# A change to a kernel

A Trainium2 kernel in Tile for eight cores. Each change is traced through the code before it is run; then its result is given, and at the end why.

## The inputs

From the reference program:

~~~python
kernel_name = 'mk_seq_postln_d1_jaxref_r4_66ff6c'
~~~

The reference program's inputs, by name, type and shape, before any split over the cores:

~~~text
L0_attn_hidden_states: bfloat16 [1, 2048, 512]
L0_attn_w_qa: bfloat16 [384, 512]
L0_attn_q_a_ln_w: bfloat16 [384]
L0_attn_w_qb: bfloat16 [3072, 384]
L0_attn_w_kva: bfloat16 [192, 512]
L0_attn_kv_a_ln_w: bfloat16 [128]
L0_attn_w_kvb: bfloat16 [4096, 128]
L0_attn_w_o: bfloat16 [512, 2048]
L0_ffn_weight: bfloat16 [512, 512]
L0_ffn_scale_weight: bfloat16 [512]
L0_ffn_bias: bfloat16 [512]
~~~

## The kernel

This version passes the check below. Lines that stand in the diff are not repeated here, as marked.

~~~python
import numpy as np
import concourse.bass as bass
from concourse import mybir
F32 = mybir.dt.float32
BF16 = mybir.dt.bfloat16
ACT = mybir.ActivationFunctionType
ALU = mybir.AluOpType
AX = mybir.AxisListType
GROUPS = [list(range(8))]
def input_shard_spec():
    return {}
def _tables():
    import ml_dtypes
    inv_freq = 1.0 / 10000.0 ** (np.arange(0, 64, 2, dtype=np.float32) / 64)
    t = np.arange(2048, dtype=np.float32)
    fr = np.outer(t, inv_freq.astype(np.float32)).astype(np.float32)
    cos, sin = np.cos(fr), np.sin(fr)
    ktab = np.concatenate([cos, sin], axis=1).reshape(8, 2, 128, 64).transpose(0, 2, 1, 3).reshape(8, 128, 128)
    qtab = np.zeros((8, 2, 128, 256), np.float32)
    for i in range(8):
        rows = np.arange(256) * 8 + i
        c, s = cos[rows].T, sin[rows].T
        qtab[i] = np.concatenate([c, c, c, c], axis=0), np.concatenate([s, s, s, s], axis=0)
    k = np.arange(128)[:, None]
    j = np.arange(16)[None, :]
    mask = np.stack([(k <= 8 * j + i) for i in range(8)]).astype(np.float32)
    cmn = np.eye(128).astype(ml_dtypes.bfloat16)
    rank = np.broadcast_to(np.arange(8, dtype=np.float32)[:, None, None], (8, 128, 16))
    percore = np.concatenate([ktab, mask, rank, qtab[:, 0], qtab[:, 1]], axis=2).astype(ml_dtypes.bfloat16)
# ... lines 30 to 36 stand in the diff
    x = ins["L0_attn_hidden_states"]
    w_qa, w_qb = ins["L0_attn_w_qa"], ins["L0_attn_w_qb"]
    w_kva, w_kvb, w_o = ins["L0_attn_w_kva"], ins["L0_attn_w_kvb"], ins["L0_attn_w_o"]
    q_ln, kv_ln = ins["L0_attn_q_a_ln_w"], ins["L0_attn_kv_a_ln_w"]
    f_w, f_s, f_b = ins["L0_ffn_weight"], ins["L0_ffn_scale_weight"], ins["L0_ffn_bias"]
    out = outs[0]
    FULL = 2048
    LMIN, LMAX = 2.0 ** -60, 2.0 ** 60
    SCALE = 192.0 ** -0.5
    with (
        tc.tile_pool(name="cst", bufs=1) as cst,
# ... lines 48 to 56 stand in the diff
        cmn = cst.tile([128, 128], BF16, name="cmn")
        ident = cmn[:]
        xq = cst.tile([128, 2, 512], BF16, name="xq")
        wqa = cst.tile([128, 3, 512], BF16, name="wqa")
        ctab = cst.tile([128, 672], BF16, name="ctab")
        kt = ctab[:, 0:128].rearrange("p (b d) -> p b d", b=2)
        mk, rank_col, qcos, qsin = ctab[:, 128:144], ctab[:, 144:145], ctab[:, 160:416], ctab[:, 416:672]
        kvln = cst.tile([128, 128], BF16, name="kvln")
        qln = cst.tile([128, 3], BF16, name="qln")
        wqbn = cst.tile([128, 16, 384], BF16, name="wqbn")
        wqbp = cst.tile([128, 8, 384], BF16, name="wqbp")
        wkb = cst.tile([128, 16, 128], BF16, name="wkb")
        wvl = cst.tile([128, 2, 128], BF16, name="wvl")
# ... lines 70 to 137 stand in the diff
                                 start=(k == 0), stop=(k == 3))
        ssk = wrk.tile([128, 2], F32, name="ssk")
        junk = wr1.tile([128, 128], F32, name="junk")
        for b in range(2):
            nc.scalar.activation(junk[:], kv[:, b, 0:128], ACT.Square, accum_out=ssk[:, b:b + 1])
        rk = wrk.tile([128, 2], F32, name="rk")
        nc.scalar.activation(rk[:], ssk[:], ACT.Ln, bias=eps6[:], scale=1.0 / 128)
        nc.scalar.activation(rk[:], rk[:], ACT.Exp, scale=-0.5)
# ... lines 146 to 189 stand in the diff
        nc.scalar.activation(rq[:], ssq[:], ACT.Ln, bias=eps6[:], scale=1.0 / 384)
# ... lines 191 to 328 stand in the diff
            nc.gpsimd.iota(far[:], pattern=[[1, 1024]], base=0, channel_multiplier=-8,
                           allow_small_or_imprecise_dtypes=True)
            rank_f = wrk.tile([128, 1], F32, name="rank_f")
# ... lines 332 to 353 stand in the diff
                l = wrk.tile([128, 1], F32, name="lx")
                nc.scalar.activation(Sx[:, 0:nk], Sx[:, 0:nk], ACT.Exp, scale=SCALE, accum_out=l[:])
# ... lines 356 to 362 stand in the diff
                        nc.tensor.transpose(tp[:, b, :], Pn[:, 512 * c + 128 * b:512 * c + 128 * b + 128], ident)
                    PT = wrk.tile([128, 4, 128], BF16, name="PT")
# ... lines 365 to 407 stand in the diff
                inc = cc.remote_dma_broadcast_einops(zall[:], zo[:], remote_sem=recv, repeat="R p f -> S p R f")
                cc.wait_inc(recv, inc, acquire=[zall[:]])
            nc.sync.dma_start(
# ... lines 411 to 419 stand in the diff
~~~

## The check

Each version is built for the chip and then run in the instruction-level simulator with its race detector on. The run must end, and the outputs must be finite and agree with the reference within bounds. A version can fail by a data race, a semaphore race, a deadlock, NaN or inf, wrong values, a read of memory that it has not written, or a refusal by the build. The simulator fills memory that was never written with NaN and refuses most reads of bytes that still belong to an earlier tile. Tile gives a tile its slot at its first write; tiles of one tag take their slots in the order in which the code first writes them, while other ready work may be reordered; a deadlock over slots is found when the kernel is built. The race detector takes semaphore waits and drains, with what follows from them, as order. Queue order serves between TensorE's matmuls and transposes, except in the row-tile case below; on another engine it does not order a compute instruction's write after an earlier compute instruction's read, whatever the distance. It also counts as data races, when nothing orders them, two engines on one PSUM bank and 32-partition quadrant, reads included; two matmuls from different row tiles of one tiling mode into one bank and quadrant; and two Pool instructions in which different Q7 cores both read or both write the same 16 partitions, the cores being counted from each operand's start partition. A wait on an engine's compute instruction covers its earlier compute instructions. Most reads of SBUF or PSUM bytes last written under another tensor's name are refused, padding included.

## Change 1, to the kernel above

~~~diff
--- before.py
+++ after.py
@@ -30,7 +30,6 @@
     return cmn, percore
 def kernel(tc, ins, outs):
     nc = tc.nc
-    pid = nc.partition_id()
     cmn_np, percore_np = _tables()
     cmn_d = nc.inline_tensor(cmn_np, name="cmntab")
     percore_d = nc.inline_tensor(percore_np, name="coretab")
@@ -48,9 +47,9 @@
         tc.tile_pool(name="wrk", bufs=2) as wrk,
         tc.tile_pool(name="wr1", bufs=1) as wr1,
         tc.tile_pool(name="pp", bufs=3) as pp,
-        tc.psum_pool(name="psS", bufs=2) as psS,
-        tc.psum_pool(name="psO", bufs=1) as psO,
-        tc.psum_pool(name="psM", bufs=2) as psM,
+        tc.psum_pool(name="psS", bufs=4) as psS,
+        tc.psum_pool(name="psO", bufs=2) as psO,
+        tc.psum_pool(name="psM", bufs=1) as psM,
     ):
         xkv = cst.tile([128, 2, 512], BF16, name="xkv")
         wkva = cst.tile([128, 2, 512], BF16, name="wkva")
@@ -70,68 +69,65 @@
         wol = cst.tile([128, 4, 256], BF16, name="wol")
         fw = cst.tile([128, 4, 512], BF16, name="fw")
         fs = cst.tile([128, 4], BF16, name="fs")
-        fb = cst.tile([128, 512], BF16, name="fb")
+        fb = cst.tile([1, 512], BF16, name="fb")
         eps6 = cst.tile([128, 1], F32, name="eps6")
         eps5 = cst.tile([128, 1], F32, name="eps5")
         ones = cst.tile([128, 128], BF16, name="ones")
+        warm = cst.tile([128, 512], BF16, name="warm")
         nc.scalar.preload_act_table_set("natural_log_exp_and_others")
         nc.vector.memset(ones[:], 1.0)
+        nc.vector.memset(warm[:], 0.0)
         nc.vector.memset(eps6[:], 1e-6)
         nc.vector.memset(eps5[:], 1e-5)
+        nc.sync.dma_start(out=wkva[:, 0, :], in_=w_kva[0:128, :])
+        nc.sync.dma_start(out=wkva[0:64, 1, :], in_=w_kva[128:192, :])
+        nc.gpsimd.dma_start(out=cmn[:], in_=cmn_d[:, :])
+        nc.gpsimd.dma_start(out=kvln[:], in_=kv_ln[:].unsqueeze(0).partition_broadcast(128))
+        nc.gpsimd.dma_start(out=qln[:], in_=q_ln[:].rearrange("(j p) -> p j", p=128))
+        pid = nc.partition_id()
         xrow = x[0]
         xint = xrow.rearrange("(b p i) d -> i p b d", b=2, p=128, i=8)
         xblk = xrow.rearrange("(i b p) d -> i p b d", i=8, b=2, p=128)
         nc.sync.dma_start(out=xkv[:], in_=xblk[bass.ds(pid, 1)].squeeze(0))
-        nc.gpsimd.dma_start(out=cmn[:], in_=cmn_d[:, :])
-        nc.sync.dma_start(out=wkva[:, 0, :], in_=w_kva[0:128, :])
-        nc.sync.dma_start(out=wkva[0:64, 1, :], in_=w_kva[128:192, :])
+        nc.sync.dma_start(out=wqa[:], in_=w_qa[:, :].rearrange("(j p) d -> p j d", p=128))
         nc.sync.dma_start(out=xq[:], in_=xint[bass.ds(pid, 1)].squeeze(0))
         nc.sync.dma_start(out=ctab[:], in_=percore_d[bass.ds(pid, 1)].squeeze(0))
-        nc.gpsimd.dma_start(out=kvln[:], in_=kv_ln[:].unsqueeze(0).partition_broadcast(128))
-        nc.gpsimd.dma_start(out=qln[:], in_=q_ln[:].rearrange("(j p) -> p j", p=128))
-        nc.sync.dma_start(out=wqa[:], in_=w_qa[:, :].rearrange("(j p) d -> p j d", p=128))
         wqb3 = w_qb[:, :].rearrange("(h r) q -> r h q", r=192)
         wqbe = w_qb[:, :].rearrange("(p e r) q -> e r p q", e=2, r=192)
         wkvb3 = w_kvb[:, :].rearrange("(h r) q -> r h q", r=256)
-        for g in range(4):
-            hs = slice(4 * g, 4 * g + 4)
-            nc.sync.dma_start(out=wqbn[:, hs, :], in_=wqb3[0:128, hs, :])
-            nc.sync.dma_start(out=wkb[:, hs, :], in_=wkvb3[0:128, hs, :])
+        def load_heads(eng, lo, n):
+            hs = slice(lo, lo + n)
+            ps = slice(lo // 2, (lo + n) // 2)
+            eng.dma_start(out=wqbn[:, hs, :], in_=wqb3[0:128, hs, :])
+            eng.dma_start(out=wkb[:, hs, :], in_=wkvb3[0:128, hs, :])
             for e in range(2):
-                nc.sync.dma_start(out=wqbp[64 * e:64 * e + 64, 2 * g:2 * g + 2, :], in_=wqbe[e, 128:192, 2 * g:2 * g + 2, :])
-        nc.sync.dma_start(
-            out=wvl[:],
-            in_=w_kvb[:, :].rearrange("(i h r) q -> i r h q", i=8, h=2, r=256)[bass.ds(pid, 1)].squeeze(0)[128:256],
-        )
-        nc.sync.dma_start(
-            out=wol[:],
-            in_=w_o[:, :].rearrange("(t p) (i c) -> i p t c", p=128, i=8)[bass.ds(pid, 1)].squeeze(0),
-        )
-        nc.sync.dma_start(out=fw[:], in_=f_w[:, :].rearrange("(t p) d -> p t d", p=128))
-        nc.sync.dma_start(out=fs[:], in_=f_s[:].rearrange("(t p) -> p t", p=128))
-        nc.sync.dma_start(out=fb[:], in_=f_b[:].unsqueeze(0).partition_broadcast(128))
-        def copy(i, out, in_):
-            if i % 2:
-                nc.vector.tensor_copy(out, in_)
-            else:
-                nc.scalar.copy(out, in_)
+                eng.dma_start(out=wqbp[64 * e:64 * e + 64, ps, :], in_=wqbe[e, 128:192, ps, :])
+        load_heads(nc.sync, 0, 4)
+        load_heads(nc.sync, 4, 4)
+        wt = psS.tile([128, 512], F32, name="S")
+        for _ in range(9):
+            nc.tensor.matmul(wt[:], lhsT=ones[:], rhs=warm[:], start=True, stop=True)
         def transpose_x(src, name):
-            ps = psM.tile([128, 4, 256], BF16, name="m")
-            for b in range(2):
-                for k in range(4):
-                    nc.tensor.transpose(ps[:, k, b * 128:(b + 1) * 128], src[:, b, k * 128:(k + 1) * 128], ident)
             dst = cst.tile([128, 4, 256], BF16, name=name)
-            nc.vector.tensor_copy(dst[:, 0:2], ps[:, 0:2])
-            nc.scalar.copy(dst[:, 2:4], ps[:, 2:4])
+            for half in range(2):
+                ps = psS.tile([128, 2, 256], BF16, name="S")
+                for k in range(2):
+                    for b in range(2):
+                        c = 2 * half + k
+                        nc.tensor.transpose(ps[:, k, b * 128:(b + 1) * 128], src[:, b, c * 128:(c + 1) * 128], ident)
+                if half:
+                    nc.scalar.copy(dst[:, 2:4], ps[:])
+                else:
+                    nc.vector.tensor_copy(dst[:, 0:2], ps[:])
             return dst
-        xkvT = transpose_x(xkv, "xkvT")
         wkvaT = cst.tile([128, 4, 192], BF16, name="wkvaT")
-        ps = psM.tile([128, 4, 192], BF16, name="m")
+        ps = psO.tile([128, 4, 192], BF16, name="o")
         for k in range(4):
             nc.tensor.transpose(ps[:, k, 0:128], wkva[:, 0, k * 128:(k + 1) * 128], ident)
             nc.tensor.transpose(ps[:, k, 128:192], wkva[0:64, 1, k * 128:(k + 1) * 128], ident[0:64, 0:64])
         nc.vector.tensor_copy(wkvaT[:], ps[:])
-        kv = psM.tile([128, 2, 192], F32, name="m")
+        xkvT = transpose_x(xkv, "xkvT")
+        kv = psO.tile([128, 2, 192], F32, name="o")
         for b in range(2):
             for k in range(4):
                 nc.tensor.matmul(kv[:, b, :], lhsT=xkvT[:, k, b * 128:(b + 1) * 128], rhs=wkvaT[:, k, :],
@@ -146,44 +142,61 @@
         pay = cst.tile([128, 768], BF16, name="pay")
         payK = pay[:, 0:512].rearrange("p (a b k) -> p a b k", a=2, b=2)
         payV = pay[:, 512:768].rearrange("p (b v) -> p b v", b=2)
-        for b in range(2):
-            nc.vector.scalar_tensor_tensor(payV[:, b, :], kv[:, b, 0:128], rk[:, b:b + 1], kvln[:], ALU.mult, ALU.mult)
         t1 = wr1.tile([128, 2, 2, 32], F32, name="t1")
         t2 = wr1.tile([128, 2, 2, 32], F32, name="t2")
         kp = kv[:, :, 128:192].rearrange("p b (a d) -> p b a d", a=2)
-        kh = wr1.tile([128, 2, 128], BF16, name="kh")
-        for a in range(2):
-            nc.vector.tensor_mul(t1[:, :, a], kp[:, :, a], kt[:, :, 0:32])
-            nc.vector.tensor_mul(t2[:, :, a], kp[:, :, 1 - a], kt[:, :, 32:64])
-        nc.vector.tensor_sub(kh[:, :, 0:32], t1[:, :, 0], t2[:, :, 0])
-        nc.vector.tensor_add(kh[:, :, 32:64], t1[:, :, 1], t2[:, :, 1])
-        nc.vector.tensor_copy(kh[:, :, 64:96], kh[:, :, 32:64])
-        nc.vector.tensor_scalar_mul(kh[:, :, 96:128], kh[:, :, 0:32], -1.0)
-        ps = psM.tile([128, 2, 2, 128], BF16, name="m")
+        kh = wr1.tile([128, 2, 4, 32], BF16, name="kh")
+        nc.vector.tensor_mul(t1[:], kp, kt[:, :, 0:32].unsqueeze(2).broadcast_to([128, 2, 2, 32]))
+        nc.vector.tensor_mul(t2[:], kp, kt[:, :, 32:64].unsqueeze(2).broadcast_to([128, 2, 2, 32]))
+        nc.vector.tensor_sub(kh[:, :, 0], t1[:, :, 0], t2[:, :, 1])
+        nc.vector.tensor_add(kh[:, :, 1], t1[:, :, 1], t2[:, :, 0])
+        nc.vector.tensor_add(kh[:, :, 2], t1[:, :, 1], t2[:, :, 0])
+        nc.vector.tensor_sub(kh[:, :, 3], t2[:, :, 1], t1[:, :, 0])
+        ps = psM.tile([128, 2, 128], BF16, name="m")
         for b in range(2):
-            nc.tensor.transpose(ps[:, 0, b, :], payV[:, b, :], ident)
-            nc.tensor.transpose(ps[:, 1, b, :], kh[:, b, :], ident)
-        nc.vector.tensor_copy(payK[:], ps[:])
+            nc.tensor.transpose(ps[:, b, :], kh[:, b].rearrange("p a d -> p (a d)"), ident)
+        nc.vector.tensor_copy(payK[:, 1], ps[:])
+        ps = psM.tile([128, 2, 128], BF16, name="y")
+        for b in range(2):
+            nc.vector.scalar_tensor_tensor(payV[:, b, :], kv[:, b, 0:128], rk[:, b:b + 1], kvln[:], ALU.mult, ALU.mult)
+            nc.tensor.transpose(ps[:, b, :], payV[:, b, :], ident)
+        nc.vector.tensor_copy(payK[:, 0], ps[:])
         kvall = cst.tile([128, 8, 768], BF16, name="kvall")
         with tc.collective(replica_groups=GROUPS, shared_outs=[kvall[:]], sems=1) as cc:
             (recv,) = cc.sems
             inc = cc.remote_dma_broadcast_einops(kvall[:], pay[:], remote_sem=recv, repeat="R p f -> S p R f")
+            with tc.issue_after(cc.last_trigger.ins):
+                load_heads(nc.gpsimd, 8, 4)
+                load_heads(nc.gpsimd, 12, 4)
+                nc.gpsimd.dma_start(
+                    out=wvl[:],
+                    in_=w_kvb[:, :].rearrange("(i h r) q -> i r h q", i=8, h=2, r=256)[bass.ds(pid, 1)].squeeze(0)[128:256],
+                )
+                nc.gpsimd.dma_start(
+                    out=wol[:],
+                    in_=w_o[:, :].rearrange("(t p) (i c) -> i p t c", p=128, i=8)[bass.ds(pid, 1)].squeeze(0),
+                )
+                nc.gpsimd.dma_start(out=fs[:], in_=f_s[:].rearrange("(t p) -> p t", p=128))
+                nc.gpsimd.dma_start(out=fb[:], in_=f_b[:].unsqueeze(0))
+                nc.gpsimd.dma_start(out=fw[:], in_=f_w[:, :].rearrange("(t p) d -> p t d", p=128))
             cc.wait_inc(recv, inc, acquire=[kvall[:]])
-        xqT = transpose_x(xq, "xqT")
         wqaT = cst.tile([128, 4, 384], BF16, name="wqaT")
         for j in range(3):
-            ps = psM.tile([128, 4, 128], BF16, name="m")
+            ps = psS.tile([128, 4, 128], BF16, name="S")
             for k in range(4):
                 nc.tensor.transpose(ps[:, k, :], wqa[:, j, k * 128:(k + 1) * 128], ident)
-            copy(j, wqaT[:, :, j * 128:(j + 1) * 128], ps[:])
-        cq = psS.tile([128, 4, 256], F32, name="S")
+            (nc.vector.tensor_copy if j == 1 else nc.scalar.copy)(wqaT[:, :, j * 128:(j + 1) * 128], ps[:])
+        xqT = transpose_x(xq, "xqT")
+        sq = wr1.tile([128, 3, 256], BF16, name="sq")
+        ssq = psM.tile([128, 256], F32, name="m")
+        cqs = []
         for j in range(3):
+            cq = psS.tile([128, 256], F32, name="S")
+            cqs.append(cq)
             for k in range(4):
-                nc.tensor.matmul(cq[:, j, :], lhsT=wqaT[:, k, j * 128:(j + 1) * 128], rhs=xqT[:, k, :],
+                nc.tensor.matmul(cq[:], lhsT=wqaT[:, k, j * 128:(j + 1) * 128], rhs=xqT[:, k, :],
                                  start=(k == 0), stop=(k == 3))
-        sq = wr1.tile([128, 3, 256], BF16, name="sq")
-        nc.scalar.activation(sq[:], cq[:, 0:3, :], ACT.Square)
-        ssq = psM.tile([128, 256], F32, name="m")
+            nc.scalar.activation(sq[:, j], cq[:], ACT.Square)
         for j in range(3):
             nc.tensor.matmul(ssq[:], lhsT=ones[:], rhs=sq[:, j, :], start=(j == 0), stop=(j == 2))
         rq = wr1.tile([128, 256], F32, name="rq")
@@ -191,138 +204,180 @@
         nc.scalar.activation(rq[:], rq[:], ACT.Exp, scale=-0.5)
         cqn = cst.tile([128, 3, 256], BF16, name="cqn")
         for j in range(3):
-            nc.vector.scalar_tensor_tensor(cqn[:, j, :], cq[:, j, :], qln[:, j:j + 1], rq[:], ALU.mult, ALU.mult)
+            nc.vector.scalar_tensor_tensor(cqn[:, j, :], cqs[j][:], qln[:, j:j + 1], rq[:], ALU.mult, ALU.mult)
         wc = cst.tile([128, 3, 16, 128], BF16, name="wc")
         wp = cst.tile([128, 3, 8, 128], BF16, name="wp")
-        qn = cst.tile([128, 2, 8, 256], BF16, name="qn")
-        qp = cst.tile([128, 2, 8, 256], BF16, name="qp")
-        for g in range(4):
-            pt = psM.tile([128, 2, 3, 128], BF16, name="m")
+        qn = cst.tile([128, 16, 256], BF16, name="qn")
+        qp = cst.tile([128, 8, 2, 256], BF16, name="qp")
+        qpv = qp[:].rearrange("d p e q -> d (p e) q")
+        turn = [0]
+        def bank(shape, dt, hot):
+            turn[0] += 1
+            names = ("m", "y") if not hot else ("m", "S", "y", "S")
+            n = names[turn[0] % len(names)]
+            return (psS if n == "S" else psM).tile(shape, dt, name=n)
+        def proj_wp(g, hot):
+            pt = bank([128, 2, 3, 128], BF16, hot)
             for p in range(2):
                 for j in range(3):
                     nc.tensor.transpose(pt[:, p, j], wqbp[:, 2 * g + p, j * 128:(j + 1) * 128], ident)
             nc.vector.tensor_copy(wp[:, :, 2 * g:2 * g + 2, :].rearrange("c j p d -> c p j d"), pt[:])
-            for p in range(2):
-                ps = psS.tile([128, 2, 512], F32, name="S")
-                for e in range(2):
-                    for j in range(3):
-                        nc.tensor.matmul(ps[:, e, j * 128:(j + 1) * 128],
-                                         lhsT=wqbn[:, 4 * g + 2 * p + e, j * 128:(j + 1) * 128],
-                                         rhs=wkb[:, 4 * g + 2 * p + e, :], start=True, stop=True)
-                for e in range(2):
-                    copy(e, wc[:, :, 4 * g + 2 * p + e, :], ps[:, e, 0:384].rearrange("c (j d) -> c j d", j=3))
-            pe = psM.tile([128, 2, 256], F32, name="m")
+        def proj_wc(h, hot):
+            ps = bank([128, 3, 128], F32, hot)
+            for j in range(3):
+                nc.tensor.matmul(ps[:, j, :], lhsT=wqbn[:, h, j * 128:(j + 1) * 128], rhs=wkb[:, h, :], start=True,
+                                 stop=True)
+            (nc.vector.tensor_copy if h % 2 else nc.scalar.copy)(wc[:, :, h, :], ps[:])
+        def proj_qp(g, hot):
+            pe = bank([128, 2, 256], F32, hot)
             for p in range(2):
                 for j in range(3):
                     nc.tensor.matmul(pe[:, p], lhsT=wp[:, j, 2 * g + p, :], rhs=cqn[:, j, :], start=(j == 0),
                                      stop=(j == 2))
+            qe = wrk.tile([128, 2, 256], BF16, name="qe")
+            nc.scalar.copy(qe[:], pe[:])
             for e in range(2):
-                src = pe[64 * e:64 * e + 64]
                 for d, tab in ((0, qcos), (1, qsin)):
-                    nc.vector.tensor_mul(qp[64 * d:64 * d + 64, e, 2 * g:2 * g + 2, :], src,
+                    nc.vector.tensor_mul(qp[64 * d:64 * d + 64, 2 * g:2 * g + 2, e, :], qe[64 * e:64 * e + 64],
                                          tab[64 * e:64 * e + 64].unsqueeze(1).broadcast_to([64, 2, 256]))
-            for p in range(2):
-                pq = psM.tile([128, 2, 256], F32, name="m")
-                for e in range(2):
-                    for j in range(3):
-                        nc.tensor.matmul(pq[:, e, :], lhsT=wc[:, j, 4 * g + 2 * p + e, :], rhs=cqn[:, j, :],
-                                         start=(j == 0), stop=(j == 2))
-                nc.scalar.copy(qn[:, :, 2 * g + p, :], pq[:])
+        def proj_qn(h, hot):
+            pq = bank([128, 2, 256], F32, hot)
+            for e in range(2):
+                for j in range(3):
+                    nc.tensor.matmul(pq[:, e, :], lhsT=wc[:, j, h + e, :], rhs=cqn[:, j, :], start=(j == 0),
+                                     stop=(j == 2))
+            (nc.vector.tensor_copy if (h // 2) % 2 else nc.scalar.copy)(qn[:, h:h + 2, :], pq[:])
+        for g in range(2):
+            proj_wp(g, True)
+            for h in range(4):
+                proj_wc(4 * g + h, True)
+        for g in range(2):
+            proj_qp(g, True)
+            proj_qn(4 * g, True)
+            proj_qn(4 * g + 2, True)
         woT = wr1.tile([128, 2, 512], BF16, name="Pn")
-        for h in range(2):
-            ps = psM.tile([128, 512], BF16, name="m")
+        wovl = cst.tile([128, 2, 512], BF16, name="wovl")
+        wov = cst.tile([128, 16, 512], BF16, name="wov")
+        fwT = cst.tile([128, 4, 512], BF16, name="fwT")
+        fws = wr1.tile([128, 4, 512], BF16, name="far")
+        def wo_t(h):
+            ps = bank([128, 512], BF16, False)
             for t in range(4):
                 nc.tensor.transpose(ps[:, t * 128:(t + 1) * 128], wol[:, t, h * 128:(h + 1) * 128], ident)
-            copy(h, woT[:, h, :], ps[:])
-        wovl = cst.tile([128, 2, 512], BF16, name="wovl")
-        for h in range(2):
-            ps = psM.tile([128, 512], F32, name="m")
+            nc.vector.tensor_copy(woT[:, h, :], ps[:])
+        def wov_mm(h):
+            ps = bank([128, 512], F32, False)
             nc.tensor.matmul(ps[:], lhsT=wvl[:, h, :], rhs=woT[:, h, :], start=True, stop=True)
-            copy(h, wovl[:, h, :], ps[:])
-        wov = cst.tile([128, 8, 1024], BF16, name="wov")
-        with tc.collective(replica_groups=GROUPS, shared_outs=[wov[:]], sems=1) as cc:
-            (recv,) = cc.sems
-            inc = cc.remote_dma_broadcast_einops(wov[:], wovl[:].rearrange("p h d -> p (h d)"), remote_sem=recv,
-                                                 repeat="R p f -> S p R f")
-            cc.wait_inc(recv, inc, acquire=[wov[:]])
-        fwT = cst.tile([128, 4, 512], BF16, name="fwT")
-        fws = wr1.tile([128, 4, 512], BF16, name="far")
-        for t in range(4):
+            nc.vector.tensor_copy(wovl[:, h, :], ps[:])
+        def wov_send():
+            with tc.collective(replica_groups=GROUPS, shared_outs=[wov[:]], sems=1) as cc:
+                (recv,) = cc.sems
+                inc = cc.remote_dma_broadcast_einops(wov[:].rearrange("p (r h) d -> p r (h d)", r=8),
+                                                     wovl[:].rearrange("p h d -> p (h d)"), remote_sem=recv,
+                                                     repeat="R p f -> S p R f")
+                cc.wait_inc(recv, inc, acquire=[wov[:]])
+        def ffn_scale(t):
             nc.vector.tensor_scalar_mul(fws[:, t, :], fw[:, t, :], fs[:, t:t + 1])
-        for k in range(4):
-            ps = psM.tile([128, 512], BF16, name="m")
+        def ffn_t(k):
+            ps = bank([128, 512], BF16, False)
             for t in range(4):
                 nc.tensor.transpose(ps[:, t * 128:(t + 1) * 128], fws[:, t, k * 128:(k + 1) * 128], ident)
-            copy(k, fwT[:, k, :], ps[:])
-        def layer_norm(y, o):
-            st = wrk.tile([128, 6], F32, name="bnst")
-            mv = wrk.tile([128, 2], F32, name="bnmv")
-            rs = wrk.tile([128, 1], F32, name="bnrs")
-            nc.vector.bn_stats(st[:], y)
-            nc.vector.bn_aggr(mv[:], st[:])
-            nc.scalar.activation(rs[:], mv[:, 1:2], ACT.Ln, bias=eps5[:])
-            nc.scalar.activation(rs[:], rs[:], ACT.Exp, scale=-0.5)
-            nc.vector.tensor_scalar(o[:], y, mv[:, 0:1], rs[:], ALU.subtract, ALU.mult)
-        units = []
-        for pair in (1, 0):
-            for e in range(2):
-                for kb in range(8 * pair + 8):
-                    units.append((pair, e, kb))
-        acc_t, o_t, oT_t, cnt_t = {}, {}, {}, {}
+            nc.vector.tensor_copy(fwT[:, k, :], ps[:])
+        fill = []
+        for g in (2, 3):
+            fill.append([lambda g=g: proj_wp(g, False)])
+            for h in range(0, 4, 2):
+                fill.append([lambda h=4 * g + h: proj_wc(h, False), lambda h=4 * g + h + 1: proj_wc(h, False)])
+            fill.append([lambda g=g: proj_qp(g, False)])
+            fill.append([lambda h=4 * g: proj_qn(h, False)])
+            fill.append([lambda h=4 * g + 2: proj_qn(h, False)])
+        fill.append([lambda: wo_t(0), lambda: wo_t(1)])
+        fill.append([lambda: wov_mm(0), lambda: wov_mm(1), wov_send])
+        for t in range(4):
+            fill.append([lambda t=t: ffn_scale(t)])
+        for t in range(4):
+            fill.append([lambda t=t: ffn_t(t)])
+        groups = [(1, (0, 1)), (1, (2, 3)), (0, (0, 1)), (0, (2,)), (0, (3,))]
+        acc_t, o_t, oT_t, cnt_t, y_t, z_t = {}, {}, {}, {}, {}, {}
         def emit_scores(u):
-            pair, e, kb = u
+            pair, quads, kb = u
+            n = len(quads)
             q0 = max(0, 16 * (kb - 8 * pair))
             qs = slice(128 * pair + q0, 128 * pair + 128)
             KT = kvall[:, kb // 2, (kb % 2) * 128:(kb % 2) * 128 + 128]
             KP = kvall[:, kb // 2, 256 + (kb % 2) * 128:256 + (kb % 2) * 128 + 128]
-            S = psS.tile([128, 2, 4, 128], F32, name="S")
-            for g in range(2):
-                nc.tensor.matmul(S[:, g, :, q0:], lhsT=KT, rhs=qn[:, e, 4 * g:4 * g + 4, qs], start=True, stop=False)
-            for g in range(2):
-                nc.tensor.matmul(S[:, g, :, q0:], lhsT=KP, rhs=qp[:, e, 4 * g:4 * g + 4, qs], start=False, stop=True)
-            P = pp.tile([128, 2, 4, 128], BF16, name="P")
-            nc.scalar.activation(P[:, :, :, q0:], S[:, :, :, q0:], ACT.Exp, scale=SCALE)
+            Ss = [psS.tile([128, 4, 128], F32, name="S") for _ in quads]
+            for S, qd in zip(Ss, quads):
+                nc.tensor.matmul(S[:, :, q0:], lhsT=KT, rhs=qn[:, 4 * qd:4 * qd + 4, qs], start=True, stop=False)
+            for S, qd in zip(Ss, quads):
+                nc.tensor.matmul(S[:, :, q0:], lhsT=KP, rhs=qpv[:, 4 * qd:4 * qd + 4, qs], start=False, stop=True)
+            P = pp.tile([128, n, 4, 128], BF16, name="P%d" % n)
+            for i, S in enumerate(Ss):
+                nc.scalar.activation(P[:, i, :, q0:], S[:, :, q0:], ACT.Exp, scale=SCALE)
             if kb >= 8 * pair:
                 Pd = P[:, :, :, q0:q0 + 16].rearrange("p g h q -> p (g h) q")
-                nc.vector.tensor_mul(Pd, Pd, mk.unsqueeze(1).broadcast_to([128, 8, 16]))
+                nc.vector.tensor_mul(Pd, Pd, mk.unsqueeze(1).broadcast_to([128, 4 * n, 16]))
             return P
         def emit_pv(u, P):
-            pair, e, kb = u
+            pair, quads, kb = u
+            n = len(quads)
             q0 = max(0, 16 * (kb - 8 * pair))
             nkb = 8 * pair + 8
             V = kvall[:, kb // 2, 512 + (kb % 2) * 128:512 + (kb % 2) * 128 + 128]
             if kb == 0:
-                acc_t[e] = wrk.tile([128, 2, 4, 128], BF16, name="acc")
-                o_t[e] = psO.tile([128, 2, 4, 128], F32, name="o")
-                nc.vector.tensor_copy(acc_t[e][:], P[:])
+                acc_t[u[:2]] = wrk.tile([128, n, 4, 128], BF16, name="acc%d" % n)
+                for qd in quads:
+                    o_t[pair, qd] = psO.tile([128, 4, 128], F32, name="o")
+            acc = acc_t[u[:2]]
+            if kb == 0:
+                nc.vector.tensor_copy(acc[:], P[:])
             else:
-                nc.vector.tensor_add(acc_t[e][:, :, :, q0:], acc_t[e][:, :, :, q0:], P[:, :, :, q0:])
-            for g in range(2):
-                nc.tensor.matmul(o_t[e][:, g, :, q0:], lhsT=V, rhs=P[:, g, :, q0:], start=(kb == 0),
+                nc.vector.tensor_add(acc[:, :, :, q0:], acc[:, :, :, q0:], P[:, :, :, q0:])
+            for i, qd in enumerate(quads):
+                nc.tensor.matmul(o_t[pair, qd][:, :, q0:], lhsT=V, rhs=P[:, i, :, q0:], start=(kb == 0),
                                  stop=(kb == nkb - 1), skip_group_check=True)
             if kb == nkb - 1:
-                finish_group(pair, e)
-        def finish_group(pair, e):
-            if e == 0:
-                oT_t[pair] = wrk.tile([128, 2, 8, 128], BF16, name="oT")
+                for i, qd in enumerate(quads):
+                    finish_quad(pair, qd, acc[:, i])
+        def o_proj(pair, oT, heads, first=False, last=False):
+            if first:
+                y_t[pair] = psM.tile([128, 512], F32, name="y")
+                nc.tensor.matmul(y_t[pair][:], lhsT=ident, rhs=xq[:, pair, :], start=True, stop=False)
+            for h in heads:
+                nc.tensor.matmul(y_t[pair][:], lhsT=oT[:, h, :], rhs=wov[:, h, :], start=False,
+                                 stop=(last and h == heads[-1]))
+        def finish_quad(pair, qd, acc):
+            if qd == 0:
+                oT_t[pair] = wrk.tile([128, 16, 128], BF16, name="oT")
                 cnt_t[pair] = wrk.tile([1, 4], F32, name="cnt")
             oT = oT_t[pair]
-            ob = wrk.tile([128, 2, 4, 128], F32, name="ob")
-            nc.vector.tensor_copy(ob[:], o_t[e][:])
-            ri = wrk.tile([128, 2, 4, 128], F32, name="ri")
-            for g in range(2):
-                lp = psM.tile([128, 4, 128], F32, name="m")
-                nc.tensor.matmul(lp[:], lhsT=ones[:], rhs=acc_t[e][:, g], start=True, stop=True)
-                lc = wrk.tile([128, 4, 128], F32, name="lc")
-                nc.vector.tensor_scalar(lc[:], lp[:], LMIN, LMAX, ALU.max, ALU.min)
-                bad = wr1.tile([1, 4, 128], F32, name="bad")
-                nc.vector.scalar_tensor_tensor(bad[:], lp[0:1], 1.0, lc[0:1], ALU.mult, ALU.is_equal,
-                                               accum_out=cnt_t[pair][:, 2 * e + g:2 * e + g + 1])
-                nc.scalar.activation(ri[:, g], lc[:], ACT.Ln)
-                nc.scalar.activation(ri[:, g], ri[:, g], ACT.Exp, scale=-1.0)
-            nc.vector.tensor_mul(oT[:, e].rearrange("p (g h) q -> p g h q", g=2), ob[:], ri[:])
-            if e == 1:
-                finish_pair(pair, oT)
+            tail = pair == 0 and qd == 3
+            ob = o_t[pair, qd]
+            if not tail:
+                ob = wrk.tile([128, 4, 128], F32, name="ob")
+                (nc.vector.tensor_copy if qd % 2 else nc.scalar.copy)(ob[:], o_t[pair, qd][:])
+            lp = psM.tile([128, 4, 128], F32, name="m")
+            nc.tensor.matmul(lp[:], lhsT=ones[:], rhs=acc, start=True, stop=True)
+            lc = wrk.tile([128, 4, 128], F32, name="lc")
+            nc.vector.tensor_scalar(lc[:], lp[:], LMIN, LMAX, ALU.max, ALU.min)
+            ri = wrk.tile([128, 4, 128], F32, name="ri")
+            nc.scalar.activation(ri[:], lc[:], ACT.Ln)
+            nc.scalar.activation(ri[:], ri[:], ACT.Exp, scale=-1.0)
+            bad = wr1.tile([1, 4, 128], F32, name="bad")
+            nc.vector.scalar_tensor_tensor(bad[:], lp[0:1], 1.0, lc[0:1], ALU.mult, ALU.is_equal,
+                                           accum_out=cnt_t[pair][:, qd:qd + 1])
+            nc.vector.tensor_mul(oT[:, 4 * qd:4 * qd + 4, :], ob[:], ri[:])
+            if pair == 0 and qd:
+                o_proj(pair, oT, range(4 * qd - 4 if qd == 1 else 4 * qd, 4 * qd + 4), first=(qd == 1), last=(qd == 3))
+            if qd == 3:
+                if pair == 1:
+                    o_proj(pair, oT, range(16), first=True, last=True)
+                rest(pair)
+                good_f = wrk.tile([1, 1], F32, name="good_f")
+                nc.vector.reduce_sum(out=good_f[:], in_=cnt_t[pair][:], axis=AX.X)
+                good = wrk.tile([1, 1], mybir.dt.int32, name="good")
+                nc.vector.tensor_copy(good[:], good_f[:])
+                z_t[pair] = z_t[pair], good
         def exact_attention(pair, oT):
             nk = 1024 * (pair + 1)
             far = wr1.tile([128, 1024], F32, name="far")
@@ -332,22 +387,18 @@
             nc.vector.tensor_copy(rank_f[:], rank_col)
             nc.vector.tensor_scalar(far[:], far[:], rank_f[:], -3.0e38, ALU.is_gt, ALU.mult)
             for h in range(16):
-                e, p = h // 8, h % 8
                 qs = slice(128 * pair, 128 * pair + 128)
                 Sx = wr1.tile([128, 2048], F32, name="Sx")
-                for half in range(pair + 1):
-                    S = psS.tile([128, 2, 512], F32, name="S")
-                    for g in range(2):
-                        r = 4 * half + 2 * g
-                        nc.tensor.matmul(S[:, g, :], lhsT=qn[:, e, p, qs], rhs=kvall[:, r:r + 2, 0:256], start=True,
-                                         stop=False)
-                        nc.tensor.matmul(S[:, g, :], lhsT=qp[:, e, p, qs], rhs=kvall[:, r:r + 2, 256:512], start=False,
-                                         stop=True)
-                    dst = Sx[:, 1024 * half:1024 * half + 1024]
-                    if half == pair:
-                        nc.vector.tensor_add(dst, S[:].rearrange("p g k -> p (g k)"), far[:])
+                for c in range(2 * pair + 2):
+                    S = psS.tile([128, 512], F32, name="S")
+                    r = 2 * c
+                    nc.tensor.matmul(S[:], lhsT=qn[:, h, qs], rhs=kvall[:, r:r + 2, 0:256], start=True, stop=False)
+                    nc.tensor.matmul(S[:], lhsT=qpv[:, h, qs], rhs=kvall[:, r:r + 2, 256:512], start=False, stop=True)
+                    dst = Sx[:, 512 * c:512 * c + 512]
+                    if c >= 2 * pair:
+                        nc.vector.tensor_add(dst, S[:], far[:, 512 * (c - 2 * pair):512 * (c - 2 * pair) + 512])
                     else:
-                        nc.vector.tensor_copy(dst, S[:].rearrange("p g k -> p (g k)"))
+                        nc.vector.tensor_copy(dst, S[:])
                 m = wrk.tile([128, 1], F32, name="mx")
                 nc.vector.reduce_max(out=m[:], in_=Sx[:, 0:nk], axis=AX.X)
                 nc.vector.tensor_scalar_sub(Sx[:, 0:nk], Sx[:, 0:nk], m[:])
@@ -356,7 +407,7 @@
                 nc.vector.reciprocal(l[:], l[:])
                 Pn = wr1.tile([128, 2048], BF16, name="Pn")
                 nc.vector.tensor_scalar_mul(Pn[:, 0:nk], Sx[:, 0:nk], l[:])
-                o = psO.tile([128, 2, 4, 128], F32, name="o")
+                o = psO.tile([128, 4, 128], F32, name="o")
                 for c in range(nk // 512):
                     tp = psM.tile([128, 4, 128], BF16, name="m")
                     for b in range(4):
@@ -365,43 +416,41 @@
                     nc.vector.tensor_copy(PT[:], tp[:])
                     for b in range(4):
                         kb = 4 * c + b
-                        nc.tensor.matmul(o[:, 0, 0, :], lhsT=kvall[:, kb // 2, 512 + (kb % 2) * 128:640 + (kb % 2) * 128],
+                        nc.tensor.matmul(o[:, 0, :], lhsT=kvall[:, kb // 2, 512 + (kb % 2) * 128:640 + (kb % 2) * 128],
                                          rhs=PT[:, b, :], start=(kb == 0), stop=(kb == nk // 128 - 1))
-                nc.vector.tensor_copy(oT[:, e, p, :], o[:, 0, 0, :])
-        def rest(pair, oT, zo):
-            yp = psM.tile([128, 512], F32, name="m")
-            for h in range(16):
-                e, p = h // 8, h % 8
-                nc.tensor.matmul(yp[:], lhsT=oT[:, e, p, :], rhs=wov[:, p, e * 512:(e + 1) * 512],
-                                 start=(h == 0), stop=(h == 15))
-            y = wr1.tile([128, 512], F32, name="y")
-            nc.vector.tensor_add(y[:], yp[:], xq[:, pair, :])
+                nc.vector.tensor_copy(oT[:, h, :], o[:, 0, :])
+        def layer_norm(y, o):
+            st = wrk.tile([128, 6], F32, name="bnst")
+            mv = wrk.tile([128, 2], F32, name="bnmv")
+            rs = wrk.tile([128, 1], F32, name="bnrs")
+            nc.vector.bn_stats(st[:], y)
+            nc.vector.bn_aggr(mv[:], st[:])
+            nc.vector.tensor_scalar(rs[:], mv[:, 1:2], 1e-5, -0.5, ALU.add, ALU.pow)
+            nc.vector.tensor_scalar(o[:], y, mv[:, 0:1], rs[:], ALU.subtract, ALU.mult)
+        def rest(pair, again=False):
+            if not again:
+                z_t[pair] = wrk.tile([128, 512], BF16, name="zo")
+            zo = z_t[pair][0] if again else z_t[pair]
+            zp = psM.tile([128, 512], F32, name="m")
+            nc.tensor.matmul(zp[:], lhsT=ones[0:1, :], rhs=fb[:], start=True, stop=False)
             x1 = wrk.tile([128, 512], BF16, name="x1")
-            layer_norm(y[:], x1)
-            x1b = wr1.tile([128, 512], F32, name="x1b")
-            nc.vector.tensor_add(x1b[:], x1[:], fb[:])
-            ps = psM.tile([128, 4, 128], BF16, name="m")
+            layer_norm(y_t[pair][:], x1)
+            nc.tensor.matmul(zp[:], lhsT=ident, rhs=x1[:], start=False, stop=False)
+            ps = psS.tile([128, 4, 128], BF16, name="S")
             for k in range(4):
                 nc.tensor.transpose(ps[:, k, :], x1[:, k * 128:(k + 1) * 128], ident)
             x1T = wrk.tile([128, 4, 128], BF16, name="x1T")
             nc.vector.tensor_copy(x1T[:], ps[:])
-            zp = psM.tile([128, 512], F32, name="m")
             for k in range(4):
-                nc.tensor.matmul(zp[:], lhsT=x1T[:, k, :], rhs=fwT[:, k, :], start=(k == 0), stop=(k == 3))
-            z = wr1.tile([128, 512], F32, name="z")
-            nc.vector.tensor_add(z[:], zp[:], x1b[:])
-            layer_norm(z[:], zo)
-        def finish_pair(pair, oT):
-            good_f = wrk.tile([1, 1], F32, name="good_f")
-            nc.vector.reduce_sum(out=good_f[:], in_=cnt_t[pair][:], axis=AX.X)
-            good = wrk.tile([1, 1], mybir.dt.int32, name="good")
-            nc.vector.tensor_copy(good[:], good_f[:])
-            zo = wrk.tile([128, 512], BF16, name="zo")
-            rest(pair, oT, zo)
+                nc.tensor.matmul(zp[:], lhsT=x1T[:, k, :], rhs=fwT[:, k, :], start=False, stop=(k == 3))
+            layer_norm(zp[:], zo)
+        def deliver(pair):
+            zo, good = z_t[pair]
             rv = nc.values_load(good[:], min_val=0, max_val=2048)
             with tc.If(rv < FULL):
-                exact_attention(pair, oT)
-                rest(pair, oT, zo)
+                exact_attention(pair, oT_t[pair])
+                o_proj(pair, oT_t[pair], range(16), first=True, last=True)
+                rest(pair, again=True)
             zall = wr1.tile([128, 8, 512], BF16, name="zall")
             with tc.collective(replica_groups=GROUPS, shared_outs=[zall[:]], sems=1) as cc:
                 (recv,) = cc.sems
@@ -411,9 +460,18 @@
                 out=out[0].rearrange("(b p i) d -> b p i d", b=2, p=128, i=8)[pair], in_=zall[:]
             )
         prev = None
-        for u in units:
-            P = emit_scores(u)
-            if prev is not None:
-                emit_pv(*prev)
-            prev = (u, P)
+        for gi, (pair, quads) in enumerate(groups):
+            for kb in range(8 * pair + 8):
+                u = (pair, quads, kb)
+                P = emit_scores(u)
+                if prev is not None:
+                    emit_pv(*prev)
+                prev = (u, P)
+                if gi == 0 or fill:
+                    for _ in range(2 if gi == 0 and kb % 2 else 1):
+                        for f in (fill.pop(0) if fill and not (gi == 0 and kb == 0) else ()):
+                            f()
+                if gi == 3 and kb == 0:
+                    deliver(1)
         emit_pv(*prev)
+        deliver(0)
~~~

### Trace

1. The hunks, in order.
- `pid` moves below some loads. The PSUM pools become psS 4, psO 2, psM 1.
- `fb` shrinks to one row, and `warm` is new. Loads are reordered through `load_heads`.
- Input transposes move to tags "S" and "o", with nine warm-up matmuls into `wt`.
- The rope for K, the payload transposes and the deferred loads on gpsimd are rewritten. `cq` splits into three "S" tiles.
- The projections become closures using `bank`, over tags "m", "y" and "S", and later parts go into the list `fill`.
- Attention groups become `(pair, quads)`. Output tiles are one bank each, and `o_proj` accumulates into `y_t` with tag "y".
- `exact_attention` is reindexed. `layer_norm` uses pow, and `rest` adds the bias and residual by matmul.
- `deliver` holds the `tc.If` and the broadcast. `deliver(1)` moves to `gi == 3 and kb == 0`, and `deliver(0)` to the end.

2. PSUM space. "S" is [128, 512] F32, 2 KiB, four slots. "o" has two slots, and "m" and "y" one each, since psM has `bufs=1`. That makes 4 + 2 + 2 = 8 banks, and the PSUM page gives 8. Every tile fits 2 KiB: [128,2,3,128] BF16 is 1536 B and [128,2,192] F32 is 1536 B. It fits exactly, so "y" has one slot and no spare.

3. SBUF. New: `warm` 1 KiB, P1 3 KiB, `acc1` 2 KiB, `qe` 2 KiB. `ob` and `ri` drop from 4 KiB to 2 KiB per slot with two slots each, and `y`, `x1b` and `z` go. The net is a decrease.

4. K rope. Is the sign right when `t2` no longer swaps halves? Now t2[a] = kp[a]·sin. `kh[:, :, 0]` = t1[0] − t2[1] = k0·c − k1·s; `kh[:, :, 1]` = k1·c + k0·s; slot 2 repeats slot 1; slot 3 = t2[1] − t1[0], the negative of slot 0. These equal the removed lines.

5. Start-up tiles. `wt` is written and not read, so its slot frees after nine matmuls. `warm` and `ones` are memset in full first. The upper half of `wkva[:, 1]` stays unwritten, and only `wkva[0:64, 1, ...]` is read. `kv` takes the second "o" slot and is last read by the payV lines. The three `cqs` tiles hold three "S" slots until the `cqn` lines, and no "S" tile is requested between. `ssq` takes "m" after the kh payload copy frees it.

6. Operand legality. `fb[:]` with `ones[0:1, :]` is a K=1 matmul, both BF16. `layer_norm(zp[:], zo)` reads PSUM on VectorE, one PSUM tensor each time. `bad` has `lp` in PSUM and `lc` in SBUF. In the tail, `tensor_mul` reads `o_t` from PSUM and `ri` from SBUF. Each is within the one-PSUM-input rule of the Trainium skill's PSUM page. In `proj_qp` both SBUF inputs start at partition 64·e, one quadrant.

7. Does `fill` finish before its results are needed? Its length is 2·6 + 2 + 4 + 4 = 22. In group 0, kb 0 pops none; odd kb 1..15 pop two each (16); even kb 2..14 pop one each (7): capacity 23. So all 22 are emitted in group 0, ahead of group 1, which reads quads 2 and 3, and ahead of any `o_proj`, which reads `wov`. Each `bank` tile is evacuated by its own closure, so "m" and "y" are free again after it.

8. Attention slots. A two-quad unit takes two "S" slots, each freed by its Exp; two units fit in four. Each two-quad group takes both "o" slots, freed by the `ob` copies in `finish_quad`, emitted before the next group's kb 0 PV. In `finish_quad`, `lp` frees "m" after `lc` and `bad`, before `zp` in `rest`. These turn over.

9. Tag "y" for pair 1. With prev = (1,(2,3),15), handled at gi 2, kb 0, `finish_quad(1, 3)` runs `o_proj(1, oT, range(16), first=True, last=True)` and then `rest(1)`. The reader `layer_norm(y_t[pair][:], x1)` comes at once, so this tile is released.

10. Tag "y" for pair 0. At gi 3, kb 0 the loop first emits scores for (0,(2,),0), then `emit_pv(*prev)` with prev = (0,(0,1),7). There nkb = 8 and kb = 7, so `finish_quad(0, 0)` and `finish_quad(0, 1)` run. The latter meets `if pair == 0 and qd:` and calls `o_proj` with `range(0, 8)`, `first=True`, `last=False`. So `y_t[0] = psM.tile(..., name="y")` is written by the identity matmul and eight head matmuls, and stays open. Its remaining writers are `o_proj` for qd 2 (heads 8–11) and qd 3 (heads 12–15). Its reader is `rest(0)`, run by `finish_quad(0, 3)` from the final `emit_pv`.

11. The same loop trip then reaches `if gi == 3 and kb == 0: deliver(1)`. Inside `with tc.If(rv < FULL):` stands `o_proj(pair, oT_t[pair], range(16), first=True, last=True)`, which makes a fresh `y_t[1] = psM.tile([128, 512], F32, name="y")` and writes it. Is a slot available? The only "y" slot belongs to `y_t[0]`, whose release depends on all its accessors, including `layer_norm(y_t[0])` in `rest(0)`, which is emitted after this If.

12. Could the scheduler run `rest(0)` ahead of the If? An If block is one unit, so later work cannot interleave with its inside. `rest(0)` needs quads 2 and 3 of pair 0, whose scores from gi 3, kb 1 onward need new "S" tiles. The If's own `exact_attention` and `rest` also write "S" tiles, earlier in the code, and one tag's tiles are first written in code order. So those scores follow the If. Likewise `lp` of `finish_quad(0, 2)`, tag "m", follows the If's "m" tiles. The cycle: the If waits for the release of `y_t[0]`, that waits for `rest(0)`, and that waits for tiles ordered after the If. That the branch is not taken for ordinary data does not help, since slots are assigned to its instructions at build time.

13. Other tags at `deliver(1)`: "o" is free, as group 3's PV tile is not yet written; one "S" tile is open and is freed by its Exp; `oT`, `cnt`, `zo` and `good` have two slots for two pairs. Only "y" is stuck. `deliver(0)` comes after `rest(0)` and would be clear.

14. Remaining places. The gpsimd loads under `tc.issue_after(cc.last_trigger.ins)` write whole tiles that `fill` or group 1 reads later under the same names, and Tile tracks these dependences. How the builder handles that attribute is not printed. The masks, `qpv` head indexing (head 4g+2p+e) and `wov[:, h, :]` (rank·2 + h) agree with one another.

15. Weighing: arithmetic, space and operand rules closed. The one open fault is the single "y" slot held by the half-accumulated `y_t[0]` across the If that asks for another "y" tile. It does not depend on data or on timing, and it would be met while the schedule is built, before any simulation. The forecast is a deadlock over slots found by the build.

Verdict before the run: it deadlocks (chance of passing: 6 in 100).

### Result

The version deadlocked.

~~~text
concourse.bass_interp.DeadlockException: Deadlock detected!
Tile y_2415 (needed by I-1273, BassTileConditionalBlock from kernel.py::450) is waiting for a slot of tag 'y' (without tag= or offset=, a tile's tag is its name) of pool 'psM' (bufs=1); all of that tag's slots are held by y_1249.
If the tiles on a line above must be live at the same time, raise bufs= for their tag or give some of them another tag.
Core 0, ins I-2465, InstRemoteDMABroadcastHostgenTriggerAnt from kernel.py::457 deadlocked waiting for instruction I-2461, InstTensorScalarPtr from kernel.py::429 to complete in instruction I-2465
Core 0, ins I-2466, InstRemoteWaitInc from kernel.py::458 deadlocked waiting for instruction I-2465, InstRemoteDMABroadcastHostgenTriggerAnt from kernel.py::457 to complete in instruction I-2466
Core 0, ins I-2467, InstDMACopy from kernel.py::459 deadlocked waiting for instruction I-2466, InstRemoteWaitInc from kernel.py::458 to complete in instruction I-2467
Core 0, ins I-2469, InstMatmult from kernel.py::311 deadlocked waiting for instruction I-2445, InstMatmult from kernel.py::441 to start in instruction I-2469
Core 0, ins I-2470, InstMatmult from kernel.py::313 deadlocked waiting for instruction I-2445, InstMatmult from kernel.py::441 to start in instruction I-2470
Core 0, ins I-2470, InstMatmult from kernel.py::313 deadlocked waiting for instruction I-2469, InstMatmult from kernel.py::311 to start in instruction I-2470
Core 0, ins I-2472, InstActivation from kernel.py::316 deadlocked waiting for instruction I-2470, InstMatmult from kernel.py::313 to complete in instruction I-2472
Core 0, ins I-2472, InstActivation from kernel.py::316 deadlocked waiting for instruction I-2445, InstMatmult from kernel.py::441 to start in instruction I-2472
Core 0, ins I-2473, InstTensorTensor from kernel.py::319 deadlocked waiting for instruction I-2472, InstActivation from kernel.py::316 to complete in instruction I-2473
Core 0, ins I-2477, InstMatmult from kernels/t
~~~

## Trying a fix

Steps 10 to 12 found this: y_1249 is `y_t[0]`, opened by `finish_quad(0, 1)`; I-1273 is the conditional block of `deliver(1)`, and y_2415 its new `y_t[1]`. With `bufs=1`, opening `y_t[0]` must wait until quad 2, after that block; `psM` has no spare bank.

~~~diff
--- before.py
+++ after.py
@@ -368,6 +368,6 @@
                                            accum_out=cnt_t[pair][:, qd:qd + 1])
             nc.vector.tensor_mul(oT[:, 4 * qd:4 * qd + 4, :], ob[:], ri[:])
-            if pair == 0 and qd:
-                o_proj(pair, oT, range(4 * qd - 4 if qd == 1 else 4 * qd, 4 * qd + 4), first=(qd == 1), last=(qd == 3))
+            if pair == 0 and qd > 1:
+                o_proj(pair, oT, range(0 if qd == 2 else 12, 4 * qd + 4), first=(qd == 2), last=(qd == 3))
             if qd == 3:
                 if pair == 1:
~~~

`y_t[0]` is first written at gi 4, kb 0, after `deliver(1)`, and released by `rest(0)` before `deliver(0)`. Heads 0 to 11 enter at quad 2 and 12 to 15 at quad 3, so all 16 are added once. The banks stay at eight and `oT` has two slots. The remaining risk is a race or wrong value that the build failure hid, since the failing version never ran. Chance of passing: 80 in 100.

The patched version stopped with an error in the simulator.

~~~text
concourse.bass_interp.WorkerFailure: Worker process crashed during simulation: 1 (exit code 1), 2 (exit code 1), 3 (exit code 1), 4 (exit code 1), 5 (exit code 1), 6 (exit code 1), 7 (exit code 1), 8 (exit code 1)
Worker 1 raised NotImplementedError: DVE TensorScalarPtr wait:S[DVE_88]>=133 out=[dt.float32@bnrs_1092_set:[[1, 128], [1, 1]]] in=[dt.float32@bnmv_1091_set+1:[[2, 128], [1, 1]], 0.00001, -0.5] op0=AluOpType.add reverse0=False op1=AluOpType.pow reverse1=False apply_transpose=False is_tensor_scalar_addr=False is_scalar_tensor_tensor=False is_tensor_tensor_scan=False negate_second_output=False  update:S[DVE_88]++1 layer=timed_kernel: pow has no VectorE implementation on trn2 (neuron-cc rejects it); use GpSimd
(The other workers' errors are in this exception's `raised`, and on stderr.)
~~~

### A second try, on top of the first

The build now gets through and the simulator runs, so the first try's cause was right and its fault is gone; a second one, which the deadlock hid, shows. The message names a DVE TensorScalarPtr from bnmv_1091 to bnrs_1092 with immediates 0.00001 and -0.5, `add` then `pow`, and says that VectorE on trn2 has no pow. That is the line `nc.vector.tensor_scalar(rs[:], mv[:, 1:2], 1e-5, -0.5, ALU.add, ALU.pow)` in `layer_norm`, which change 1 put in place of two ScalarE activations. It is the only printed use of `ALU.pow`, and every `layer_norm` call goes through it. A repair has to supply (var + 1e-5)^-0.5 on an engine that can compute it. GpSimd is the message's suggestion; the removed Ln and Exp pair already passed in the earlier kernel, and `eps5` is still memset.

~~~diff
--- before.py
+++ after.py
@@ -426,5 +426,6 @@
             nc.vector.bn_stats(st[:], y)
             nc.vector.bn_aggr(mv[:], st[:])
-            nc.vector.tensor_scalar(rs[:], mv[:, 1:2], 1e-5, -0.5, ALU.add, ALU.pow)
+            nc.scalar.activation(rs[:], mv[:, 1:2], ACT.Ln, bias=eps5[:])
+            nc.scalar.activation(rs[:], rs[:], ACT.Exp, scale=-0.5)
             nc.vector.tensor_scalar(o[:], y, mv[:, 0:1], rs[:], ALU.subtract, ALU.mult)
         def rest(pair, again=False):
~~~

Exp of -0.5 times Ln(var + 1e-5) is the same inverse root, and both functions belong to the preloaded set `natural_log_exp_and_others`. `rs` stays one [128, 1] tile, so no space or slot is added, and Tile orders VectorE and ScalarE over it. The risk left is a race or wrong value in the rest of the rewrite, since the run stopped before the outputs could be compared. Chance of passing: 82 in 100.

The patched version passed the check.

The run confirms both cures for the check; no chip ran the patched version. The `ALU.pow` line is given up, as is summing heads 0 to 7 at quad 1: they now join at quad 2. "Must wait until quad 2" is false: `deliver(1)` could likely stand after `emit_pv(*prev)` at gi 2, kb 0, before any "y" or "o" tile of pair 0 is written.

## Why change 1 failed

The message gives the first rule: a tile waits for a slot of its tag until a holder is released, and a block that is not taken at run time still needs its slots when the kernel is built. Before the change, `rest` wrote `yp`, summed all sixteen heads and read it within one call, so no such sum stood open across a `tc.If`.

The second rule comes from the simulator: VectorE has no pow on trn2. Before the change, `layer_norm` took Ln and Exp on ScalarE.

On a chip. The build stops while the instructions are being ordered, so no program exists and nothing reaches a chip.

The trace in hindsight. The forecast of a deadlock was right, and steps 10 to 12 decided it.

Step 15 is false in "The one open fault" and in "operand rules closed". Step 6 weighs where the operands of `layer_norm` lie, but not whether VectorE can compute `ALU.pow`; the build's deadlock hid that fault until the first try.

Step 14 is false in "write whole tiles": `load_heads(nc.gpsimd, 8, 4)` and `load_heads(nc.gpsimd, 12, 4)` write heads 8 to 15 of `wqbn` and `wkb` and pairs 4 to 7 of `wqbp`. The loads of `wvl`, `wol`, `fs`, `fb` and `fw` do fill their tiles. Its doubt about `cc.last_trigger.ins` rested on unprinted builder code; the patched version keeps those lines and passed, so the builder accepts them.

The recounts of step 7 hold: 22 entries, capacity 23.

To carry over. When an accumulation into a tile is spread over several loop trips, list every block emitted between its first write and its last read, untaken `tc.If` arms included. Check that none asks for a tile of that tag while all the tag's slots are held and the read that frees one must itself come after that block. When a change moves arithmetic to another engine, check also that this engine has the operation.
